# Attention stage: window mask moved into the score accumulation on TensorE, and the first layer norm's final scaling moved from VectorE to GpSimd

A Trainium2 kernel in raw Bass, reviewed for correctness before it was run.

## The reference

~~~python
import numpy as np
import jax
import jax.numpy as jnp
def _softmax(x, axis=-1):
    return jax.nn.softmax(x, axis=axis)
def _gelu(x):
    return jax.nn.gelu(x, approximate=True)
def _silu(x):
    return jax.nn.silu(x)
def _sigmoid(x):
    return jax.nn.sigmoid(x)
def _layernorm(x, axis=-1, eps=1e-05):
    m = jnp.mean(x, axis=axis, keepdims=True)
    v = jnp.var(x, axis=axis, keepdims=True)
    return (x - m) / jnp.sqrt(v + eps)
def _scatter_add(tgt, idx, src, axis=0):
    return tgt.at[idx].add(src)
def _segment_sum(src, seg, n):
    return jax.ops.segment_sum(src, seg, n)
kernel_name = 'mk_seq_postln_d1_jaxref_r4_fe2dde'
def setup_inputs(seed: int=0):
    np.random.seed(seed)
    _w = jnp.asarray
    def _L0_attn_setup():
        import jax, jax.numpy as jnp
        import numpy as np
        import math
        NUM_HEADS = 16
        ATTN_WIDTH = 64
        key = jax.random.key(seed)
        ks = jax.random.split(key, 5)
        B, S, C, H = (2, 512, 256, 256)
        scale = 0.02
        return {'x': jax.random.normal(ks[0], (B, S, C), dtype=jnp.float32), 'Wq': jax.random.normal(ks[1], (C, H), dtype=jnp.float32) * scale, 'Wk': jax.random.normal(ks[2], (C, H), dtype=jnp.float32) * scale, 'Wv': jax.random.normal(ks[3], (C, H), dtype=jnp.float32) * scale, 'Wo': jax.random.normal(ks[4], (H, C), dtype=jnp.float32) * scale}
    _L0_attn_in = _L0_attn_setup()
    def _L0_ffn_setup():
        import jax, jax.numpy as jnp
        import numpy as np
        LATENT = 256
        LEAF_W = 64
        DEPTH = 4
        N_LEAVES = 2 ** DEPTH
        N_NODES = 2 ** DEPTH - 1
        B, S = (4, 512)
        def _fff_params(key, prefix):
            ks = jax.random.split(key, 4)
            d, h, l, n = (LATENT, LEAF_W, N_LEAVES, N_NODES)
            s_in = 1.0 / np.sqrt(d).astype(np.float32)
            s_h = 1.0 / np.sqrt(h).astype(np.float32)
            return {f'{prefix}_node_w': jax.random.normal(ks[0], (n, d), jnp.float32) * s_in, f'{prefix}_node_b': jax.random.normal(ks[1], (n,), jnp.float32) * s_in, f'{prefix}_w1': jax.random.normal(ks[2], (l, d, h), jnp.float32) * s_in, f'{prefix}_b1': jnp.zeros((l, h), jnp.float32), f'{prefix}_w2': jax.random.normal(ks[3], (l, h, d), jnp.float32) * s_h, f'{prefix}_b2': jnp.zeros((l, d), jnp.float32)}
        def _fff(x, node_w, node_b, w1, b1, w2, b2):
            Bx, Sx, D = x.shape
            xf = x.reshape(-1, D)
            N = xf.shape[0]
            cur = jnp.zeros((N,), jnp.int32)
            for _ in range(DEPTH):
                pw = node_w[cur]
                score = jnp.einsum('nd,nd->n', xf, pw) + node_b[cur]
                cur = 2 * cur + 1 + (score >= 0).astype(jnp.int32)
            leaf = cur - N_NODES
            sel = jax.nn.one_hot(leaf, N_LEAVES, dtype=xf.dtype)
            hidden_all = jax.nn.relu(jnp.einsum('nd,ldh->lnh', xf, w1) + b1[:, None, :])
            hidden = hidden_all * sel.T[:, :, None]
            out = jnp.einsum('lnh,lho->no', hidden, w2) + sel @ b2
            return out.reshape(Bx, Sx, D)
        key = jax.random.key(seed)
        kx, kq, kk, kv = jax.random.split(key, 4)
        inp = {'x': jax.random.normal(kx, (B, S, LATENT), jnp.float32)}
        inp.update(_fff_params(kq, 'q'))
        inp.update(_fff_params(kk, 'k'))
        inp.update(_fff_params(kv, 'v'))
        return inp
    _L0_ffn_in = _L0_ffn_setup()
    _d = {'L0_attn_x': _L0_attn_in['x'], 'L0_attn_Wq': _L0_attn_in['Wq'], 'L0_attn_Wk': _L0_attn_in['Wk'], 'L0_attn_Wv': _L0_attn_in['Wv'], 'L0_attn_Wo': _L0_attn_in['Wo'], 'L0_ffn_q_node_w': _L0_ffn_in['q_node_w'], 'L0_ffn_q_node_b': _L0_ffn_in['q_node_b'], 'L0_ffn_q_w1': _L0_ffn_in['q_w1'], 'L0_ffn_q_b1': _L0_ffn_in['q_b1'], 'L0_ffn_q_w2': _L0_ffn_in['q_w2'], 'L0_ffn_q_b2': _L0_ffn_in['q_b2'], 'L0_ffn_k_node_w': _L0_ffn_in['k_node_w'], 'L0_ffn_k_node_b': _L0_ffn_in['k_node_b'], 'L0_ffn_k_w1': _L0_ffn_in['k_w1'], 'L0_ffn_k_b1': _L0_ffn_in['k_b1'], 'L0_ffn_k_w2': _L0_ffn_in['k_w2'], 'L0_ffn_k_b2': _L0_ffn_in['k_b2'], 'L0_ffn_v_node_w': _L0_ffn_in['v_node_w'], 'L0_ffn_v_node_b': _L0_ffn_in['v_node_b'], 'L0_ffn_v_w1': _L0_ffn_in['v_w1'], 'L0_ffn_v_b1': _L0_ffn_in['v_b1'], 'L0_ffn_v_w2': _L0_ffn_in['v_w2'], 'L0_ffn_v_b2': _L0_ffn_in['v_b2']}
    _x0 = _d['L0_attn_x']
    _d['L0_attn_x'] = jax.random.normal(jax.random.fold_in(jax.random.key(seed), 1), (8, 1024, 256), dtype=_x0.dtype)
    del _x0
    return _d
def reference(L0_attn_x, L0_attn_Wq, L0_attn_Wk, L0_attn_Wv, L0_attn_Wo, L0_ffn_q_node_w, L0_ffn_q_node_b, L0_ffn_q_w1, L0_ffn_q_b1, L0_ffn_q_w2, L0_ffn_q_b2, L0_ffn_k_node_w, L0_ffn_k_node_b, L0_ffn_k_w1, L0_ffn_k_b1, L0_ffn_k_w2, L0_ffn_k_b2, L0_ffn_v_node_w, L0_ffn_v_node_b, L0_ffn_v_w1, L0_ffn_v_b1, L0_ffn_v_w2, L0_ffn_v_b2):
    def _L0_attn_ref(x, Wq, Wk, Wv, Wo):
        import jax, jax.numpy as jnp
        import numpy as np
        import math
        NUM_HEADS = 16
        ATTN_WIDTH = 64
        B, S, C = x.shape
        H = NUM_HEADS
        dh = Wq.shape[1] // H
        def split_heads(t):
            return t.reshape(B, S, H, dh).transpose(0, 2, 1, 3)
        q = split_heads(x @ Wq)
        k = split_heads(x @ Wk)
        v = split_heads(x @ Wv)
        scores = jnp.einsum('bhqd,bhkd->bhqk', q, k) / math.sqrt(dh)
        scores = jnp.exp(scores - jnp.max(scores, axis=-1, keepdims=True))
        i = jnp.arange(S)[:, None]
        j = jnp.arange(S)[None, :]
        d = j - i
        half = ATTN_WIDTH // 2
        mask = (d <= half - 1) & (d >= -half)
        scores = jnp.where(mask, scores, 0.0)
        weights = jax.nn.softmax(scores, axis=-1)
        out = jnp.einsum('bhqk,bhkd->bhqd', weights, v)
        out = out.transpose(0, 2, 1, 3).reshape(B, S, H * dh)
        return out @ Wo
    def _L0_ffn_ref(x, q_node_w, q_node_b, q_w1, q_b1, q_w2, q_b2, k_node_w, k_node_b, k_w1, k_b1, k_w2, k_b2, v_node_w, v_node_b, v_w1, v_b1, v_w2, v_b2):
        import jax, jax.numpy as jnp
        import numpy as np
        LATENT = 256
        LEAF_W = 64
        DEPTH = 4
        N_LEAVES = 2 ** DEPTH
        N_NODES = 2 ** DEPTH - 1
        B, S = (4, 512)
        def _fff_params(key, prefix):
            ks = jax.random.split(key, 4)
            d, h, l, n = (LATENT, LEAF_W, N_LEAVES, N_NODES)
            s_in = 1.0 / np.sqrt(d).astype(np.float32)
            s_h = 1.0 / np.sqrt(h).astype(np.float32)
            return {f'{prefix}_node_w': jax.random.normal(ks[0], (n, d), jnp.float32) * s_in, f'{prefix}_node_b': jax.random.normal(ks[1], (n,), jnp.float32) * s_in, f'{prefix}_w1': jax.random.normal(ks[2], (l, d, h), jnp.float32) * s_in, f'{prefix}_b1': jnp.zeros((l, h), jnp.float32), f'{prefix}_w2': jax.random.normal(ks[3], (l, h, d), jnp.float32) * s_h, f'{prefix}_b2': jnp.zeros((l, d), jnp.float32)}
        def _fff(x, node_w, node_b, w1, b1, w2, b2):
            Bx, Sx, D = x.shape
            xf = x.reshape(-1, D)
            N = xf.shape[0]
            cur = jnp.zeros((N,), jnp.int32)
            for _ in range(DEPTH):
                pw = node_w[cur]
                score = jnp.einsum('nd,nd->n', xf, pw) + node_b[cur]
                cur = 2 * cur + 1 + (score >= 0).astype(jnp.int32)
            leaf = cur - N_NODES
            sel = jax.nn.one_hot(leaf, N_LEAVES, dtype=xf.dtype)
            hidden_all = jax.nn.relu(jnp.einsum('nd,ldh->lnh', xf, w1) + b1[:, None, :])
            hidden = hidden_all * sel.T[:, :, None]
            out = jnp.einsum('lnh,lho->no', hidden, w2) + sel @ b2
            return out.reshape(Bx, Sx, D)
        q = _fff(x, q_node_w, q_node_b, q_w1, q_b1, q_w2, q_b2)
        k = _fff(x, k_node_w, k_node_b, k_w1, k_b1, k_w2, k_b2)
        v = _fff(x, v_node_w, v_node_b, v_w1, v_b1, v_w2, v_b2)
        scale = 1.0 / np.sqrt(LATENT).astype(np.float32)
        attn = jax.nn.softmax(jnp.einsum('bqd,bkd->bqk', q, k) * scale, axis=-1)
        return jnp.einsum('bqk,bkd->bqd', attn, v)
    x = L0_attn_x
    x = _layernorm(x + _L0_attn_ref(x, L0_attn_Wq, L0_attn_Wk, L0_attn_Wv, L0_attn_Wo), axis=-1)
    x = _layernorm(x + _L0_ffn_ref(x, L0_ffn_q_node_w, L0_ffn_q_node_b, L0_ffn_q_w1, L0_ffn_q_b1, L0_ffn_q_w2, L0_ffn_q_b2, L0_ffn_k_node_w, L0_ffn_k_node_b, L0_ffn_k_w1, L0_ffn_k_b1, L0_ffn_k_w2, L0_ffn_k_b2, L0_ffn_v_node_w, L0_ffn_v_node_b, L0_ffn_v_w1, L0_ffn_v_b1, L0_ffn_v_w2, L0_ffn_v_b2), axis=-1)
    return x
_drawn_inputs = setup_inputs
def setup_inputs(seed=0):
    import zlib
    import numpy as np
    out = dict(_drawn_inputs(seed))
    spreads = {'L0_ffn_q_b1': (0.0, 0.8),
     'L0_ffn_q_b2': (0.0, 0.8),
     'L0_ffn_k_b1': (0.0, 0.8),
     'L0_ffn_k_b2': (0.0, 0.8),
     'L0_ffn_v_b1': (0.0, 0.628),
     'L0_ffn_v_b2': (0.0, 0.324)}
    factors = {'L0_attn_Wq': 8.0,
     'L0_attn_Wk': 8.0,
     'L0_attn_Wv': 8.0,
     'L0_attn_Wo': 8.0,
     'L0_ffn_q_node_w': 4.778,
     'L0_ffn_q_node_b': 8.0,
     'L0_ffn_q_w1': 5.577,
     'L0_ffn_q_w2': 4.635,
     'L0_ffn_k_node_w': 4.694,
     'L0_ffn_k_node_b': 8.0,
     'L0_ffn_k_w1': 5.46,
     'L0_ffn_k_w2': 4.635,
     'L0_ffn_v_node_b': 4.153}
    for name, (base, spread) in spreads.items():
        noise = np.random.default_rng([zlib.crc32(name.encode()), seed]).standard_normal(out[name].shape)
        drawn = base * np.exp(spread * noise) if base else spread * noise
        out[name] = jnp.asarray(drawn.astype(out[name].dtype))
    for name, factor in factors.items():
        out[name] = (out[name] * factor).astype(out[name].dtype)
    return out
~~~

## The kernel before

This version passed the check below.

Parts that the change does not touch are left out, as marked.

~~~python
from contextlib import ExitStack
import concourse.bass as bass
from concourse import mybir
from concourse.alu_op_type import AluOpType as ALU
ACT = mybir.ActivationFunctionType
F32 = mybir.dt.float32
F32R = mybir.dt.float32r
BF16 = mybir.dt.bfloat16
P = 128
LN_EPS = 1e-5
B, S, C = 8, 1024, 256
HEADS, DH = 16, 16
WIN = 64
HALO = WIN // 2
QT = S // P
NBLK = S // WIN
GH = 8
DV = DH + 1
XPAD = HALO + S + (P - HALO)
VT = XPAD // P
KPAD = HALO + S + HALO
STEPS = GH * QT
SPLIT_ROWS = 6 * DH
ROWS = SPLIT_ROWS + 3
JOBS = {
    0: ["m", "V0", "V1", "T0", "T1", "q0", "q1", "k0", "k1", "d0", "V2", "V3", "V4", "S0", "X0", "X1"],
    1: ["m", "X2", "X3", "q0", "T0", "T1", "q1", "k0", "k1", "d0", "O0", "O1", "O2", "O3"],
}
PROJ = "qkd"
WIN_LAG, TOTAL_LAG, PAIR_LAG = 9, 18, 19
EXP_LAGS = 10, 11
WEIGHT_LAG = 12
PV_LAGS = 15, 16
STACK_INC = 16 * 6
def present(kind, b, g):
    u = 2 * b + g
    return {
        "m": 1 <= u <= 2 * B,
        "T": 2 <= u <= 2 * B + 1,
        "q": 0 <= u + 1 < 2 * B, "k": 0 <= u + 1 < 2 * B, "d": 0 <= u + 1 < 2 * B,
        "X": b + 1 < B,
        "V": 0 <= b < B, "S": 0 <= b < B,
# ... lines 43 to 58 left out
ALL_JOBS = "mTqkXVSO"
SPLIT_JOBS = "mTqkX"
# ... lines 61 to 68 left out
        eng.wait_ge(sem, value)
        alone(eng)
def window_attention(nc, x, w_q, w_k, w_v, w_o, x1):
    with ExitStack() as ctx:
        def sb(name, shape, dt=F32):
            return ctx.enter_context(nc.sbuf_tensor(name, shape, dt))
        def psum(name, shape):
            return ctx.enter_context(nc.psum_tensor(name, shape, F32))
        def sem(name):
            return ctx.enter_context(nc.semaphore(name))
        ident = sb("ident", [P, P])
        ones = sb("ones", [P, 1])
        window = sb("window", [P, WIN])
        neg_half = sb("neg_half", [P, QT])
        w_hi = sb("w_hi", [P, 4, 2, C], F32R)
        w_lo = sb("w_lo", [P, 4, 2, C], F32R)
        x_in = sb("x_in", [P, QT, C])
        xt_hi = sb("xt_hi", [P, 2, XPAD], F32R)
        xt_lo = sb("xt_lo", [P, 2, XPAD], F32R)
        q_parts = sb("q_parts", [P, 4, S], BF16)
        k_parts = sb("k_parts", [P, 4, S], BF16)
        d_parts = sb("d_parts", [P, 4, S // 2], BF16)
        k_diff = d_parts[:, 2:4, :].rearrange("p a s -> p (a s)").bitcast(F32)
        rest = sb("rest", [P, S // 2])
        q_stack = [sb(f"q_stack{g}", [P, GH, S], BF16) for g in (0, 1)]
# ... lines 94 to 134 left out
        s_twice = sem("proj_part_copied")
        s_mmid = sem("max_mid")
        s_mparts = sem("max_parts")
        s_mrow = sem("max_rows_stored")
        s_stack = [sem(f"stack_loaded{h}") for h in range(GH)]
        s_diff = sem("diff_scores")
        s_half = sem("half_scores")
        s_above = sem("above_ready")
        s_max = sem("row_max_done")
        s_win = sem("window_scores")
        s_e1 = sem("first_exp")
        s_e2 = sem("second_exp")
        s_less = sem("window_exp_less_one")
        s_ww = sem("window_weights")
        s_pv = sem("pv_done")
        s_tot = sem("totals")
        s_inv = sem("inverse")
        s_att = sem("attention_pair")
        s_vsum1 = sem("v_sum_copied")
        s_vwin = [sem(f"v_win_loaded{g}") for g in (0, 1)]
        s_stats = sem("stats_ready")
        s_mv = sem("mean_var_ready")
        s_veps = sem("var_eps_ready")
        s_rstd = sem("rstd_ready")
        s_norm = sem("x1_ready")
        s_store = sem("x1_stored")
        block = ctx.enter_context(nc.Block())
        def x_tiles(t, b):
            return t[bass.ds(b, 1), :, :].rearrange("o (t p) c -> p (o t) c", p=P)
        def batches(eng, unit):
            unit(-1, 0)
            unit(-1, 1)
            unit(0, 0)
            unit(0, 1)
            unit(1, 0)
            unit(1, 1)
            with eng.Fori(2, B - 1) as b:
# ... lines 172 to 176 left out
            unit(B, 1)
        def has(b, lo, hi):
            return (lo <= b < hi) if isinstance(b, int) else lo <= 2 and hi > 6
        def has_scores(b):
# ... lines 181 to 195 left out
                    continue
                drain = 3 if isinstance(b, int) and u - age == 2 * B - 1 and lag >= PV_LAGS[0] else 0
                for h in range(GH):
                    if QT * h + lag + drain == step + STEPS * (age - 1):
                        yield u - age, (g - age) % 2, h
        @block.sync
        def _(sp):
            for i, w in enumerate((w_q, w_k, w_v, w_o)):
                sp.dma_start(w_raw[:, i], w.rearrange("(a p) n -> p a n", p=P)).then_inc(s_w, 16)
            def unit(b, g):
                u = 2 * b + g
                if g == 1 and has(b, -1, 0):
                    wait_alone(sp, s_const, 17)
                if g == 0 and has(b, -1, 0):
                    sp.dma_start(x_in[:], x_tiles(x, 0)).then_inc(s_x, 16)
                if g == 0 and has(b, 2, B + 1):
                    store(b - 2)
                    wait_alone(sp, s_store, 16 * (b - 1))
                if g == 0 and has(b, 0, B - 1):
                    wait_alone(sp, s_jmm, before(ALL_JOBS, b, 0, 0))
                    sp.dma_start(x_in[:], x_tiles(x, b + 1)).then_inc(s_x, 16)
                if g == 1 and has(b, 0, B):
                    values(b, 1)
                if g == 1 and isinstance(b, int) and b == B:
                    residual(b)
# ... lines 221 to 237 left out
            def load_stack(b, g, h):
# ... lines 239 to 247 left out
                for parts, stack, cols in ((q_parts, q_stack[n], slice(0, S)),
# ... lines 249 to 254 left out
                    for i, src in enumerate(sources):
                        sp.dma_start(stack[half * i:half * i + half, h, cols], src).then_inc(s_stack[h], 16)
            def store(b):
                wait_alone(sp, s_norm, QT * (b + 1))
                sp.dma_start(x_tiles(x1, b), y[:]).then_inc(s_store, 16)
            batches(sp, unit)
            store(B - 1)
            wait_alone(sp, s_store, 16 * B)
        @block.gpsimd
        def _(pool):
            n = 0
            def const(ins):
                nonlocal n
                n += 1
                ins.then_inc(s_const, 1)
            const(nc.gpsimd.memset(ident[:], 0.0))
            const(nc.gpsimd.memset(window[:], 1.0))
            pool.wait_ge(s_const, 2)
            const(nc.gpsimd.affine_select(out=ident[:], in_=ident[:], compare_op=ALU.not_equal, fill=1.0,
                                          base=0, pattern=[[-1, P]], channel_multiplier=1))
            const(nc.gpsimd.affine_select(out=window[:], in_=window[:], compare_op=ALU.is_ge, fill=0.0,
                                          base=0, pattern=[[-1, WIN]], channel_multiplier=1))
            pool.wait_ge(s_const, 4)
            const(nc.gpsimd.affine_select(out=window[:], in_=window[:], compare_op=ALU.is_ge, fill=0.0,
                                          base=WIN - 1, pattern=[[1, WIN]], channel_multiplier=-1))
            const(nc.gpsimd.memset(ones[:], 1.0))
            const(nc.gpsimd.memset(neg_half[:], -0.5))
            for g in (0, 1):
                const(nc.gpsimd.memset(k_stack[g][0:ROWS, :, 0:HALO], 0.0))
                const(nc.gpsimd.memset(k_stack[g][0:ROWS, :, HALO + S:KPAD], 0.0))
            pool.wait_ge(s_const, 11)
            for g in (0, 1):
                const(nc.gpsimd.memset(k_stack[g][SPLIT_ROWS:ROWS, :, HALO:HALO + S], 1.0))
            pool.wait_ge(s_const, 13)
            const(nc.gpsimd.memset(v_tiles[:, :, :, DH:DV], 1.0))
            pool.wait_ge(s_const, 14)
            const(nc.gpsimd.memset(v_tiles[0:HALO, 0, :, DH:DV], 0.0))
            pool.wait_ge(s_const, 15)
            const(nc.gpsimd.memset(v_tiles[HALO:64, VT - 1, :, DH:DV], 0.0))
            assert n == 16
            pool.wait_ge(s_const, 16)
            nc.gpsimd.memset(v_tiles[64:P, VT - 1, :, DH:DV], 0.0).then_inc(s_const, 1)
            pool.wait_ge(s_const, 17)
            def unit(b, g):
                u = 2 * b + g
                if g == 0 and has(b, 2, B + 1):
                    spread(b - 2)
                for s in range(STEPS):
                    for j, kind, i in jobs(b, g, s, 3):
                        if kind == "m":
                            pool.wait_ge(s_jdone, before(ALL_JOBS, b, g, j) + 1)
                            wait(pool, s_mrow, 48 * (u - 1))
                            alone(pool)
                            nc.gpsimd.tensor_copy(m_parts[:, 1, :], m_rest[:]).then_inc(s_mmid, 1)
                            pool.wait_ge(s_mmid, u)
                            nc.gpsimd.tensor_tensor(m_parts[:, 2, :], m_rest[:], m_parts[:, 1, :],
                                                    ALU.subtract).then_inc(s_mparts, 1)
                            pool.wait_ge(s_mparts, u)
                            wait(pool, s_win, GH * (u - 2))
# ... lines 314 to 318 left out
                        if kind in PROJ:
                            k = before(PROJ, b, g, j)
                            parts = {"q": q_parts, "k": k_parts, "d": d_parts}[kind]
                            low = 3 if kind == "q" else 1
                            cols = slice(512 * i, 512 * i + 512)
                            pool.wait_ge(s_mid, k + 1)
                            nc.gpsimd.tensor_tensor(parts[:, low, cols], rest[:], parts[:, 2, cols],
                                                    ALU.subtract).then_inc(s_parts, 1)
                            copy, of = (0, 1) if kind == "q" else (3, 2)
                            nc.gpsimd.tensor_copy(parts[:, copy, cols], parts[:, of, cols]).then_inc(s_twice, 1)
                    for w, o, h in late(b, g, s, WEIGHT_LAG):
                        weights(GH * w + h, h)
                    for w, o, h in late(b, g, s, PAIR_LAG):
                        if h % 2:
                            pair(b, g, w, h // 2)
                    if s == QT * (GH - 1) + PAIR_LAG - STEPS and g == 1 and has(b, 0, B):
                        pool.wait_ge(s_jdone, before(ALL_JOBS, b, 1, 0))
                        wait(pool, s_tot, 2 * GH * b)
                        alone(pool)
                        nc.gpsimd.tensor_copy(v_sum[1][:], v_sum[0][:, GH:HEADS, :]).then_inc(s_vsum1, 1)
            def pair(b, g, w, p):
                k = 4 * w + p
                pool.wait_ge(s_inv, k + 1)
                if p == 0:
                    wait(pool, s_jdone, before(ALL_JOBS, b, g, JOBS[g].index("T1") + 1))
                t = total[:, p % 2].rearrange("p (a q) d -> p a q d", a=2)
                r = inv[:, p % 2].rearrange("p (a q) -> p a q", a=2).unsqueeze(3).to_broadcast([P, 2, QT, DH])
                dst = att[:, :, 32 * p:32 * p + 32].rearrange("p q (a d) -> p a q d", a=2)
                for a in (0, 1):
                    ins = nc.gpsimd.tensor_tensor(dst[:, a], t[:, a, :, 0:DH], r[:, a], ALU.mult)
                ins.then_inc(s_att, 1)
            def spread(b):
                pool.wait_ge(s_mv, QT * (b + 1))
                alone(pool)
                nc.gpsimd.tensor_scalar(var_eps[:], mean_var[:, :, 1], LN_EPS, None, ALU.add).then_inc(s_veps, 1)
                pool.wait_ge(s_veps, b + 1)
                nc.gpsimd.tensor_tensor(rstd[:], var_eps[:], neg_half[:], ALU.pow).then_inc(s_rstd, 1)
            def weights(k, h):
                wait_alone(pool, s_e2, k + 1)
                nc.gpsimd.tensor_scalar(w_win[:, h % 2], w_win[:, h % 2], -1.0, None, ALU.add).then_inc(s_less, 1)
                wait_alone(pool, s_less, k + 1)
                nc.gpsimd.tensor_tensor(
                    w_win[:, h % 2].rearrange("p (i j) -> p i j", j=WIN),
                    w_win[:, h % 2].rearrange("p (i j) -> p i j", j=WIN),
                    window[:].unsqueeze(1).to_broadcast([P, NBLK, WIN]), ALU.mult).then_inc(s_ww, 1)
            batches(pool, unit)
            spread(B - 1)
        @block.tensor
        def _(pe):
            pe.wait_ge(s_const, 3)
            def three(out, l_hi, l_lo, r_hi, r_lo, first, last):
                for n, (l, r) in enumerate(((l_hi, r_hi), (l_lo, r_hi), (l_hi, r_lo))):
                    ins = nc.tensor.matmul(out, l, r, start=first and n == 0, stop=last and n == 2)
                return ins
            def job(b, g, j, kind, i, part):
                u = 2 * b + g
                if part == 0:
                    wait(pe, s_jdone, before(ALL_JOBS, b, g, j))
                    if JOBS[g][j - 1] == "d0":
                        wait(pe, s_kdiff, before("d", b, g, j))
# ... lines 379 to 412 left out
                if kind == "O":
                    q = 2 * i + part
                    for c in (0, 1):
                        cols = slice(P * q, P * q + P)
                        ins = three(p_job[:, C * (q % 2):C * (q % 2) + C], at_hi[:, c, cols],
                                    at_lo[:, c, cols], w_hi[:, 3, c, :], w_lo[:, 3, c, :], c == 0, c == 1)
                if part == 1:
                    ins.then_inc(s_jmm, 1)
            def unit(b, g):
                cur = has_scores(b)
                u = 2 * b + g
                if g == 1 and has(b, -1, 0):
                    pe.wait_ge(s_wlo, 4)
                    pe.wait_ge(s_whi, 4)
                for s in range(STEPS):
                    if cur:
                        if s == 0:
                            scores(u, g, 0, s_diff)
                        if s + 1 < STEPS:
                            scores(u, g, s + 1, s_diff)
                        scores(u, g, s, s_half)
                    for part in (0, 1):
                        for j, kind, i in jobs(b, g, s, part):
                            if kind != "d":
                                job(b, g, j, kind, i, part)
# ... lines 438 to 442 left out
            def scores(u, g, s, which):
# ... lines 444 to 446 left out
                if which is s_diff:
# ... lines 448 to 450 left out
                    nc.tensor.matmul(p_diff[s % 2][:], qs, d_stack[0:SPLIT_ROWS, h, :],
                                     start=True, stop=True).then_inc(s_diff, 1)
                else:
                    wait(pe, s_max, k - 1)
                    nc.tensor.matmul(p_half[s % 2][:], qs,
                                     k_stack[g][0:SPLIT_ROWS, h, HALO + S // 2:HALO + S],
                                     start=True, stop=True).then_inc(s_half, 1)
            def window_scores(w, o, h):
                k = GH * w + h
                if h == 0:
                    pe.wait_ge(s_mrow, 48 * (w + 1))
                wait(pe, s_e2, k)
                for i in range(NBLK):
                    cols = slice(WIN * i, WIN * i + WIN)
                    ins = nc.tensor.matmul(p_win[:, cols], k_stack[o][0:ROWS, h, WIN * i:WIN * i + P],
                                           q_stack[o][0:ROWS, h, cols], start=True, stop=True)
                ins.then_inc(s_win, 1)
            def weighted_values(w, o, h, part):
                k = GH * w + h
                if part == 0:
                    pe.wait_ge(s_ww, k + 1)
                if h == 0:
                    pe.wait_ge(s_vwin[o], 24 * (w - o) + 48)
                if part == 0:
                    wait(pe, s_tot, k)
                for t in range(QT // 2 * part, QT // 2 * part + QT // 2):
                    ins = nc.tensor.matmul(p_pv[:, 2 * DV * t:2 * DV * t + 2 * DV].rearrange("p (n d) -> p n d", n=2),
                                           w_win[:, h % 2, P * t:P * t + P],
# ... lines 479 to 483 left out
        def _(act):
# ... lines 485 to 545 left out
            def exponential(k, h, again):
                if again:
                    act.wait_ge(s_e1, k + 1)
                    wait(act, s_pv, k - 1)
                    nc.scalar.activation(w_win[:, h % 2], p_win[:], ACT.Exp).then_inc(s_e2, 1)
                else:
                    act.wait_ge(s_win, k + 1)
                    nc.scalar.activation(p_win[:], p_win[:], ACT.Exp, scale=DH ** -0.5).then_inc(s_e1, 1)
            batches(act, unit)
        @block.vector
        def _(dve):
# ... lines 557 to 561 left out
            for w in range(4):
                dve.wait_ge(s_whi, w + 1)
                nc.vector.tensor_tensor(w_lo[:, w], w_raw[:, w], w_hi[:, w].bitcast(F32),
                                        ALU.subtract).then_inc(s_wlo, 1)
            def job(b, g, j, kind, i):
                u = 2 * b + g
                if kind == "d":
                    dve.wait_ge(s_dhi, before("d", b, g, j) + 1)
                    dve.wait_ge(s_parts, before(PROJ, b, g, j))
                    nc.vector.tensor_tensor(rest[:], k_diff, d_parts[:, 0, :], ALU.subtract).then_inc(s_drest, 1)
                elif kind in SPLIT_JOBS:
                    dve.wait_ge(s_jact, before(SPLIT_JOBS, b, g, j) + 1)
                else:
                    dve.wait_ge(s_jmm, before(ALL_JOBS, b, g, j) + 1)
                if kind == "m":
                    wait(dve, s_mparts, u - 1)
                    nc.vector.scalar_tensor_tensor(m_rest[:], p_job[0:64, 0:P], -1.0, m_parts[:, 0, :],
                                                   ALU.mult, ALU.subtract).then_inc(s_jdone, 1)
                if kind == "T":
                    nc.vector.tensor_tensor(at_lo[:, g, 512 * i:512 * i + 512], p_job[:],
                                            at_hi[:, g, 512 * i:512 * i + 512].bitcast(F32),
                                            ALU.subtract).then_inc(s_jdone, 1)
                if kind == "X":
                    at = HALO + 512 * (i % 2)
                    nc.vector.tensor_tensor(xt_lo[:, i // 2, at:at + 512], p_job[:],
                                            xt_hi[:, i // 2, at:at + 512].bitcast(F32),
                                            ALU.subtract).then_inc(s_jdone, 1)
                if kind in "qk":
                    if kind == "k" and i == 0:
# ... lines 591 to 593 left out
                    nc.vector.tensor_tensor(rest[:], p_job[:], parts[:, int(kind == "q"), 512 * i:512 * i + 512],
                                            ALU.subtract).then_inc(s_jdone, 1)
                    if kind == "k" and i == 1:
                        nc.vector.tensor_tensor(k_diff, k_diff, p_job[:], ALU.subtract).then_inc(s_kdiff, 1)
                if kind == "S":
                    wait(dve, s_vsum1, b)
                    nc.vector.tensor_copy(v_sum[0][:, :, 0:DH],
                                          p_job[:, 0:C].rearrange("p (h d) -> p h d", d=DH)).then_inc(s_jdone, 1)
                if kind == "O":
                    if i == 0:
                        dve.wait_ge(s_xres, 16 * b)
                    nc.vector.tensor_tensor(y[:, 2 * i:2 * i + 2].rearrange("p t c -> p (t c)"), p_job[:],
                                            y[:, 2 * i:2 * i + 2].rearrange("p t c -> p (t c)"),
                                            ALU.add).then_inc(s_jdone, 1)
                    for q in range(2 * i, 2 * i + 2):
                        dve.wait_ge(s_jdone, before(ALL_JOBS, b, g, j) + 1)
                        nc.vector.bn_stats(stats[:, q], y[:, q]).then_inc(s_stats, 1)
                    for q in range(2 * i, 2 * i + 2):
                        dve.wait_ge(s_stats, QT * (b - 1) + q + 1)
                        alone(dve)
                        nc.vector.bn_aggr(mean_var[:, q], stats[:, q]).then_inc(s_mv, 1)
            def normalise(b, q):
                dve.wait_ge(s_rstd, b + 1)
                nc.vector.tensor_scalar(y[:, q], y[:, q], mean_var[:, q, 0:1], rstd[:, q:q + 1],
                                        ALU.subtract, ALU.mult).then_inc(s_norm, 1)
            def unit(b, g):
                cur = has_scores(b)
                u = 2 * b + g
                for s in range(STEPS):
                    h, q = s // QT, s % QT
                    if cur:
                        k = STEPS * u + s
                        dve.wait_ge(s_above, k + 1)
                        dve.wait_ge(s_half, k + 1)
                        alone(dve)
                        nc.vector.tensor_tensor_reduce(
                            out=above[:, s % 4], in0=p_half[s % 2][:], in1=above[:, s % 4], scale=1.0, scalar=-3.0e38,
                            op0=ALU.add, op1=ALU.max, accum_out=row_max[g][:, s:s + 1]).then_inc(s_max, 1)
                    if g == 0 and has(b, 2, B + 1) and 1 <= s <= QT:
                        normalise(b - 2, s - 1)
                    for j, kind, i in jobs(b, g, s, 2):
                        if kind != "V":
                            job(b, g, j, kind, i)
                    for w, o, hh in late(b, g, s, TOTAL_LAG):
                        totals(b, w, o, hh)
                    for w, o, hh in late(b, g, s, PAIR_LAG):
                        if hh % 2:
                            k = GH * w + hh
                            dve.wait_ge(s_tot, k + 1)
                            nc.vector.reciprocal(inv[:, hh // 2 % 2],
                                                 total[:, hh // 2 % 2, :, DH]).then_inc(s_inv, 1)
            def totals(b, w, o, h):
# ... lines 646 to 650 left out
                    dve.wait_ge(s_jdone, before(ALL_JOBS, b, 1, 0))
                if h == 0 and o == 1:
                    dve.wait_ge(s_vsum1, b)
                bank = p_pv[:, 0:2 * QT * DV].rearrange("p (q n d) -> p q n d", n=2, d=DV)
                for n in (0, 1):
                    rows = slice(64 * n, 64 * n + 64)
                    ins = nc.vector.tensor_tensor(total[rows, h // 2 % 2, QT * (h % 2):QT * (h % 2) + QT, :],
                                                  bank[rows, :, n, :],
                                                  v_sum[o][rows, h, :].unsqueeze(1).to_broadcast([64, QT, DV]),
                                                  ALU.add)
                ins.then_inc(s_tot, 1)
            batches(dve, unit)
            for q in range(QT):
                normalise(B - 1, q)
NETS = 3
LEAVES, LEAF_W = 16, 64
NODES = LEAVES - 1
NODE_PAD = 16
NCOL = NETS * LEAVES
TILE = 256
N_TILES = (B * S + LEAVES * (TILE - 1)) // TILE
TAB = 48
STRIDE = B * S + TILE
SPARE = LEAVES * STRIDE
IN_ROWS = SPARE + TILE
OUT_ROWS = N_TILES * TILE
THRESHOLDS = B * S // TILE
TREE = 8
PICK = 4
SETUP = 10
PIECES = 6
ITEMS = [(n, i) for n in range(NETS) for i in range(N_TILES)]
LAST = len(ITEMS)
STEPS2 = B * QT
QK_JOBS = 8
QK_FIRST = 2 * N_TILES + 12
QK_EVERY = 4
X_TILES = 6
Y_TILES = 3
LEAD = 4
GROUP = 16
def leaf_attention(nc, x1, nets, out):
    with ExitStack() as ctx:
        def sb(name, shape, dt=F32):
            return ctx.enter_context(nc.sbuf_tensor(name, shape, dt))
        def psum(name, shape):
            return ctx.enter_context(nc.psum_tensor(name, shape, F32))
        def sem(name):
            return ctx.enter_context(nc.semaphore(name))
        xs = [nc.dram_tensor(f"sorted_x{n}", (IN_ROWS, C), F32).ap() for n in range(NETS)]
        ys = [nc.dram_tensor(f"sorted_y{n}", (OUT_ROWS, C), F32).ap() for n in range(NETS)]
        SLOT = 69632
# ... lines 703 to 852 left out
        TAB_ZERO = 2
        TAB_NET = [TAB_ZERO + 10 + 8 * (n + 1) for n in range(NETS)]
# ... lines 855 to 888 left out
        def _(sp):
# ... lines 890 to 896 left out
            def weights(n):
# ... lines 898 to 905 left out
                for r in (0, 32):
                    sp.dma_start(w1[s][r:r + 1, :, 4, :].bitcast(F32), c1.unsqueeze(0)).then_inc(s_wl[n], 16)
                sp.dma_start(b2[s][:], c2.rearrange("l c -> (l c)").partition_broadcast(P)).then_inc(s_wl[n], 16)
            weights(0)
# ... lines 910 to 949 left out
            for g in range(STEPS2 + 2):
# ... lines 951 to 953 left out
                if g >= 2:
                    sp.wait_ge(s_norm, g - 1)
                    sp.dma_start(tile_rows(out, g - 2), y[:, (g - 2) % 4]).then_inc(s_store[(g - 2) % 4], 16)
            for i in range(4):
                sp.wait_ge(s_store[i], 16 * STEPS2 // 4)
        @block.gpsimd
        def _(pool):
            nc.gpsimd.memset(ident[:], 0.0).then_inc(s_set, 1)
            nc.gpsimd.memset(earlier[:], 1.0).then_inc(s_set, 1)
            nc.gpsimd.memset(node_raw[:], 0.0).then_inc(s_set, 1)
# ... lines 964 to 979 left out
            def scatter(n, b, rows, done):
                for t in range(QT):
                    where = slot[:, b, NETS * t + n:NETS * t + n + 1]
                    pool.indirect_dma_start(xs[n][:, :], bass.IndirectOffsetOnAxis(ap=where, axis=0),
                                            rows[:, t, :], None, bounds_check=IN_ROWS - 1).then_inc(done, 16)
            def again(k):
                b = k % B
# ... lines 987 to 1017 left out
            for g in range(STEPS2):
# ... lines 1019 to 1027 left out
                nc.gpsimd.tensor_scalar(var_eps[:, g % 2:g % 2 + 1], mean_var[:, g % 2, 1:2], LN_EPS, None,
                                        ALU.add).then_inc(s_veps, 1)
                pool.wait_ge(s_veps, g + 1)
                nc.gpsimd.tensor_tensor(rstd[:, g % 2:g % 2 + 1], var_eps[:, g % 2:g % 2 + 1], neg_half[:],
                                        ALU.pow).then_inc(s_rstd, 1)
        @block.tensor
        def _(pe):
# ... lines 1035 to 1310 left out
        def _(dve):
# ... lines 1312 to 1314 left out
            dve.wait_ge(s_small, 16 * 2 * NETS)
            nc.vector.tensor_scalar(node_b[:], node_b[:], -1.0, None, ALU.mult).then_inc(s_nb, 1)
            dve.wait_ge(s_nhi, 1)
            nc.vector.tensor_tensor(node_lo[:].rearrange("p c n -> p (c n)"), p_rank[:, 0:96],
                                    node_hi[:].rearrange("p c n -> p (c n)").bitcast(F32),
                                    ALU.subtract).then_inc(s_nlo, 1)
            def lows(b):
                for i in range(4):
# ... lines 1323 to 1325 left out
                    nc.vector.tensor_tensor(xt_lo[:, :, cols], p_x[k % 2][:].rearrange("p (c n) -> p c n", c=2),
                                            xt_hi[:, :, cols].bitcast(F32), ALU.subtract).then_inc(s_rlo, 1)
            def tree(b):
                dve.wait_ge(s_rn, b + 1)
                if b == 0:
                    dve.wait_ge(s_nb, 1)
                nc.vector.tensor_tensor(
                    go[:].rearrange("p (t n) k -> p t (n k)", n=NETS),
                    p_node[:, 0:48 * QT].rearrange("p (t k) -> p t k", t=QT),
                    node_b[:].rearrange("p n k -> p (n k)").unsqueeze(1).to_broadcast([P, QT, 48]),
                    ALU.is_ge).then_inc(s_go, 1)
                dve.wait_ge(s_go, b + 1)
                n = 1 + TREE * b
                def branch(parent, nodes, child):
                    nonlocal n
                    nc.vector.tensor_tensor(child[:, :, 1::2], parent, go[:, :, nodes], ALU.mult).then_inc(s_tree, 1)
                    n = n + 1
                    dve.wait_ge(s_tree, n)
                    nc.vector.tensor_tensor(child[:, :, 0::2], parent, child[:, :, 1::2],
                                            ALU.subtract).then_inc(s_tree, 1)
                    n = n + 1
                    dve.wait_ge(s_tree, n)
                nc.vector.tensor_copy(level1[:, :, 1:2], go[:, :, 0:1]).then_inc(s_tree, 1)
                nc.vector.tensor_scalar(level1[:, :, 0:1], go[:, :, 0:1], -1.0, 1.0,
                                        ALU.mult, ALU.add).then_inc(s_tree, 1)
                n = n + 2
                dve.wait_ge(s_tree, n)
# ... lines 1353 to 1355 left out
            def slots(b):
# ... lines 1357 to 1362 left out
                nc.vector.tensor_tensor(rows, p_rank[:, 0:QT * NCOL].rearrange("p (t k) -> p t k", t=QT),
                                        known.unsqueeze(1).to_broadcast([P, QT, NCOL]), ALU.add).then_inc(s_pick, 1)
                dve.wait_ge(s_pick, k + 1)
                nc.vector.tensor_tensor(next_row[:], known, p_rank[:, QT * NCOL:(QT + 1) * NCOL],
                                        ALU.add).then_inc(s_pick, 1)
                nc.vector.tensor_tensor(row[:], row[:], sel[:, b, 0:QT * NETS, :], ALU.mult).then_inc(s_pick, 1)
                dve.wait_ge(s_pick, k + 3)
                nc.vector.tensor_reduce(slot_f[:, b], row[:], mybir.AxisListType.X, ALU.add).then_inc(s_pick, 1)
                dve.wait_ge(s_pick, k + 4)
                nc.vector.tensor_copy(slot[:, b, :], slot_f[:, b]).then_inc(s_slot, 1)
            def piece(n, k):
                dve.wait_ge(s_whi[n], k + 1)
                hi, lo = weight_piece(n, k)
                nc.vector.tensor_tensor(lo, lo.bitcast(F32), hi.bitcast(F32), ALU.subtract).then_inc(s_wlo[n], 1)
                if k < 4:
                    ls = slice(4 * k, 4 * k + 4)
                    dve.wait_ge(s_bhi[n], 2 * k + 2)
                    nc.vector.tensor_tensor(w1[n % 2][32:33, ls, 4, :], w1[n % 2][32:33, ls, 4, :].bitcast(F32),
                                            b1_hi[32:33].bitcast(F32), ALU.subtract).then_inc(s_blo[n], 1)
            lows(0)
            tree(0)
# ... lines 1384 to 1447 left out
            def tile_lo(j):
                dve.wait_ge(s_fhi, j + 1)
                nc.vector.tensor_tensor(xt2_lo[:, j % 2].rearrange("p c n -> p (c n)"), p_one[j % 2][:],
                                        xt2_hi[:, j % 2].rearrange("p c n -> p (c n)").bitcast(F32),
                                        ALU.subtract).then_inc(s_flo, 1)
            def hidden(j):
                dve.wait_ge(s_hhi, j + 1)
                rows = slice(0, LEAF_W)
                nc.vector.scalar_tensor_tensor(hid[LEAF_W:P, j % 2], p_hid[j % 2][rows], 0.0,
                                               hid[rows, j % 2].bitcast(F32), ALU.max,
                                               ALU.subtract).then_inc(s_hlo, 1)
            def evacuate(j):
                n, i = ITEMS[j]
# ... lines 1461 to 1465 left out
                nc.vector.tensor_tensor(yo[:, j % 3], p_y[j % 2].rearrange("p (t c) -> p t c", t=2),
                                        b2[n % 2][:, bass.ds(leaf * C, C)].unsqueeze(1).to_broadcast([P, 2, C]),
                                        ALU.add).then_inc(s_ev, 1)
            def qk_part(b, r):
                net, _, cols = job_part(b, r)
                dve.wait_ge(s_qhi, QK_JOBS * b + r + 1)
                nc.vector.tensor_tensor(qk_lo[b % 2][:, net, :, cols], p_qk[:].rearrange("p (c n) -> p c n", c=2),
                                        qk_hi[b % 2][:, net, :, cols].bitcast(F32), ALU.subtract).then_inc(s_qlo, 1)
            def val_part(b, half):
                dve.wait_ge(s_vhi, 2 * b + half + 1)
                ts = slice(4 * half, 4 * half + 4)
                nc.vector.tensor_tensor(val_lo[b % 2][:, ts], raw[b % 2][:, 2, ts], val_hi[b % 2][:, ts].bitcast(F32),
                                        ALU.subtract).then_inc(s_vlo, 1)
            tile_lo(0)
            tile_lo(1)
# ... lines 1481 to 1493 left out
            for half in (0, 1):
                val_part(0, half)
            def normalise(g):
                dve.wait_ge(s_rstd, g + 1)
                nc.vector.tensor_scalar(y[:, g % 4], y[:, g % 4], mean_var[:, g % 2, 0:1], rstd[:, g % 2:g % 2 + 1],
                                        ALU.subtract, ALU.mult).then_inc(s_norm, 1)
            for g in range(STEPS2 + 3):
                if 1 <= g <= STEPS2:
# ... lines 1502 to 1504 left out
                if g < STEPS2:
# ... lines 1506 to 1509 left out
                    nc.vector.tensor_scalar(neg_top[:, g % 2:g % 2 + 1], top[:, g % 2:g % 2 + 1],
                                            -(C ** -0.5), None, ALU.mult).then_inc(s_ntop, 1)
                if 1 <= g <= STEPS2:
                    for j in (0, 1):
# ... lines 1514 to 1538 left out
def kernel(**inputs):
# ... lines 1540 to 1544 left out
    for name in _IN1 + _IN2:
        a = np.ascontiguousarray(inputs[name])
        arrays[f"in_{name}"] = a
        aps[name] = nc.dram_tensor(f"in_{name}", a.shape, mybir.dt.from_np(a.dtype), kind="ExternalInput").ap()
    x1 = nc.dram_tensor("x1", (B, S, C), F32).ap()
    out = nc.dram_tensor("out_0", (B, S, C), F32, kind="ExternalOutput").ap()
# ... lines 1551 to 1554 left out
~~~

## The change

The window mask becomes an additive bias. A bf16 identity matmul first writes 0 inside the window and about -30000 outside into each p_win bank, and the score matmuls accumulate on top, so the first exponential gives exactly 0 outside and exp(0) - 1 removes those weights. This drops the full-width mask multiply from GpSimd. The freed GpSimd time takes over the normalisation of y, as a subtract and a multiply per row tile, which unloads VectorE.

~~~diff
--- before.py
+++ after.py
@@ -26,8 +26,9 @@
     0: ["m", "V0", "V1", "T0", "T1", "q0", "q1", "k0", "k1", "d0", "V2", "V3", "V4", "S0", "X0", "X1"],
     1: ["m", "X2", "X3", "q0", "T0", "T1", "q1", "k0", "k1", "d0", "O0", "O1", "O2", "O3"],
 }
 PROJ = "qkd"
+OUTSIDE = -30000.0
 WIN_LAG, TOTAL_LAG, PAIR_LAG = 9, 18, 19
 EXP_LAGS = 10, 11
 WEIGHT_LAG = 12
 PV_LAGS = 15, 16
@@ -77,9 +78,10 @@
         def sem(name):
             return ctx.enter_context(nc.semaphore(name))
         ident = sb("ident", [P, P])
         ones = sb("ones", [P, 1])
-        window = sb("window", [P, WIN])
+        ident_b = sb("ident_b", [P, P], BF16)
+        outside = sb("outside", [P, WIN], BF16)
         neg_half = sb("neg_half", [P, QT])
         w_hi = sb("w_hi", [P, 4, 2, C], F32R)
         w_lo = sb("w_lo", [P, 4, 2, C], F32R)
         x_in = sb("x_in", [P, QT, C])
@@ -143,9 +145,8 @@
         s_max = sem("row_max_done")
         s_win = sem("window_scores")
         s_e1 = sem("first_exp")
         s_e2 = sem("second_exp")
-        s_less = sem("window_exp_less_one")
         s_ww = sem("window_weights")
         s_pv = sem("pv_done")
         s_tot = sem("totals")
         s_inv = sem("inverse")
@@ -155,8 +156,9 @@
         s_stats = sem("stats_ready")
         s_mv = sem("mean_var_ready")
         s_veps = sem("var_eps_ready")
         s_rstd = sem("rstd_ready")
+        s_centre = sem("x1_less_mean")
         s_norm = sem("x1_ready")
         s_store = sem("x1_stored")
         block = ctx.enter_context(nc.Block())
         def x_tiles(t, b):
@@ -204,9 +206,9 @@
                 sp.dma_start(w_raw[:, i], w.rearrange("(a p) n -> p a n", p=P)).then_inc(s_w, 16)
             def unit(b, g):
                 u = 2 * b + g
                 if g == 1 and has(b, -1, 0):
-                    wait_alone(sp, s_const, 17)
+                    wait_alone(sp, s_const, 18)
                 if g == 0 and has(b, -1, 0):
                     sp.dma_start(x_in[:], x_tiles(x, 0)).then_inc(s_x, 16)
                 if g == 0 and has(b, 2, B + 1):
                     store(b - 2)
@@ -267,16 +269,16 @@
                 nonlocal n
                 n += 1
                 ins.then_inc(s_const, 1)
             const(nc.gpsimd.memset(ident[:], 0.0))
-            const(nc.gpsimd.memset(window[:], 1.0))
+            const(nc.gpsimd.memset(outside[:], 0.0))
             pool.wait_ge(s_const, 2)
             const(nc.gpsimd.affine_select(out=ident[:], in_=ident[:], compare_op=ALU.not_equal, fill=1.0,
                                           base=0, pattern=[[-1, P]], channel_multiplier=1))
-            const(nc.gpsimd.affine_select(out=window[:], in_=window[:], compare_op=ALU.is_ge, fill=0.0,
+            const(nc.gpsimd.affine_select(out=outside[:], in_=outside[:], compare_op=ALU.is_ge, fill=OUTSIDE,
                                           base=0, pattern=[[-1, WIN]], channel_multiplier=1))
             pool.wait_ge(s_const, 4)
-            const(nc.gpsimd.affine_select(out=window[:], in_=window[:], compare_op=ALU.is_ge, fill=0.0,
+            const(nc.gpsimd.affine_select(out=outside[:], in_=outside[:], compare_op=ALU.is_ge, fill=OUTSIDE,
                                           base=WIN - 1, pattern=[[1, WIN]], channel_multiplier=-1))
             const(nc.gpsimd.memset(ones[:], 1.0))
             const(nc.gpsimd.memset(neg_half[:], -0.5))
             for g in (0, 1):
@@ -290,12 +292,13 @@
             pool.wait_ge(s_const, 14)
             const(nc.gpsimd.memset(v_tiles[0:HALO, 0, :, DH:DV], 0.0))
             pool.wait_ge(s_const, 15)
             const(nc.gpsimd.memset(v_tiles[HALO:64, VT - 1, :, DH:DV], 0.0))
-            assert n == 16
-            pool.wait_ge(s_const, 16)
+            const(nc.gpsimd.tensor_copy(ident_b[:], ident[:]))
+            assert n == 17
+            pool.wait_ge(s_const, 17)
             nc.gpsimd.memset(v_tiles[64:P, VT - 1, :, DH:DV], 0.0).then_inc(s_const, 1)
-            pool.wait_ge(s_const, 17)
+            pool.wait_ge(s_const, 18)
             def unit(b, g):
                 u = 2 * b + g
                 if g == 0 and has(b, 2, B + 1):
                     spread(b - 2)
@@ -330,8 +333,10 @@
                         weights(GH * w + h, h)
                     for w, o, h in late(b, g, s, PAIR_LAG):
                         if h % 2:
                             pair(b, g, w, h // 2)
+                    if g == 0 and has(b, 2, B + 1) and 4 <= s < 4 + QT:
+                        normalise(b - 2, s - 4)
                     if s == QT * (GH - 1) + PAIR_LAG - STEPS and g == 1 and has(b, 0, B):
                         pool.wait_ge(s_jdone, before(ALL_JOBS, b, 1, 0))
                         wait(pool, s_tot, 2 * GH * b)
                         alone(pool)
@@ -352,18 +357,23 @@
                 alone(pool)
                 nc.gpsimd.tensor_scalar(var_eps[:], mean_var[:, :, 1], LN_EPS, None, ALU.add).then_inc(s_veps, 1)
                 pool.wait_ge(s_veps, b + 1)
                 nc.gpsimd.tensor_tensor(rstd[:], var_eps[:], neg_half[:], ALU.pow).then_inc(s_rstd, 1)
+            def normalise(b, q):
+                if q == 0:
+                    wait_alone(pool, s_rstd, b + 1)
+                row_mean = mean_var[:, q, 0:1].to_broadcast([P, C])
+                nc.gpsimd.tensor_tensor(y[:, q], y[:, q], row_mean, ALU.subtract).then_inc(s_centre, 1)
+                wait_alone(pool, s_centre, QT * b + q + 1)
+                nc.gpsimd.tensor_tensor(y[:, q], y[:, q], rstd[:, q:q + 1].to_broadcast([P, C]),
+                                        ALU.mult).then_inc(s_norm, 1)
             def weights(k, h):
                 wait_alone(pool, s_e2, k + 1)
-                nc.gpsimd.tensor_scalar(w_win[:, h % 2], w_win[:, h % 2], -1.0, None, ALU.add).then_inc(s_less, 1)
-                wait_alone(pool, s_less, k + 1)
-                nc.gpsimd.tensor_tensor(
-                    w_win[:, h % 2].rearrange("p (i j) -> p i j", j=WIN),
-                    w_win[:, h % 2].rearrange("p (i j) -> p i j", j=WIN),
-                    window[:].unsqueeze(1).to_broadcast([P, NBLK, WIN]), ALU.mult).then_inc(s_ww, 1)
+                nc.gpsimd.tensor_scalar(w_win[:, h % 2], w_win[:, h % 2], -1.0, None, ALU.add).then_inc(s_ww, 1)
             batches(pool, unit)
             spread(B - 1)
+            for q in range(QT):
+                normalise(B - 1, q)
         @block.tensor
         def _(pe):
             pe.wait_ge(s_const, 3)
             def three(out, l_hi, l_lo, r_hi, r_lo, first, last):
@@ -421,8 +431,9 @@
             def unit(b, g):
                 cur = has_scores(b)
                 u = 2 * b + g
                 if g == 1 and has(b, -1, 0):
+                    pe.wait_ge(s_const, 17)
                     pe.wait_ge(s_wlo, 4)
                     pe.wait_ge(s_whi, 4)
                 for s in range(STEPS):
                     if cur:
@@ -461,10 +472,15 @@
                     pe.wait_ge(s_mrow, 48 * (w + 1))
                 wait(pe, s_e2, k)
                 for i in range(NBLK):
                     cols = slice(WIN * i, WIN * i + WIN)
+                    if i % 8 == 0:
+                        bank = p_win[:, 64 * i:64 * i + 512].rearrange("p (i j) -> p i j", j=WIN)
+                        nc.tensor.matmul(bank, ident_b[:], outside[:].unsqueeze(1).to_broadcast([P, 8, WIN]),
+                                         start=True, stop=False, skip_group_check=True)
                     ins = nc.tensor.matmul(p_win[:, cols], k_stack[o][0:ROWS, h, WIN * i:WIN * i + P],
-                                           q_stack[o][0:ROWS, h, cols], start=True, stop=True)
+                                           q_stack[o][0:ROWS, h, cols], start=False, stop=i % 8 == 7,
+                                           skip_group_check=True)
                 ins.then_inc(s_win, 1)
             def weighted_values(w, o, h, part):
                 k = GH * w + h
                 if part == 0:
@@ -611,12 +627,8 @@
                     for q in range(2 * i, 2 * i + 2):
                         dve.wait_ge(s_stats, QT * (b - 1) + q + 1)
                         alone(dve)
                         nc.vector.bn_aggr(mean_var[:, q], stats[:, q]).then_inc(s_mv, 1)
-            def normalise(b, q):
-                dve.wait_ge(s_rstd, b + 1)
-                nc.vector.tensor_scalar(y[:, q], y[:, q], mean_var[:, q, 0:1], rstd[:, q:q + 1],
-                                        ALU.subtract, ALU.mult).then_inc(s_norm, 1)
             def unit(b, g):
                 cur = has_scores(b)
                 u = 2 * b + g
                 for s in range(STEPS):
@@ -628,10 +640,8 @@
                         alone(dve)
                         nc.vector.tensor_tensor_reduce(
                             out=above[:, s % 4], in0=p_half[s % 2][:], in1=above[:, s % 4], scale=1.0, scalar=-3.0e38,
                             op0=ALU.add, op1=ALU.max, accum_out=row_max[g][:, s:s + 1]).then_inc(s_max, 1)
-                    if g == 0 and has(b, 2, B + 1) and 1 <= s <= QT:
-                        normalise(b - 2, s - 1)
                     for j, kind, i in jobs(b, g, s, 2):
                         if kind != "V":
                             job(b, g, j, kind, i)
                     for w, o, hh in late(b, g, s, TOTAL_LAG):
@@ -659,10 +669,8 @@
                                                   v_sum[o][rows, h, :].unsqueeze(1).to_broadcast([64, QT, DV]),
                                                   ALU.add)
                 ins.then_inc(s_tot, 1)
             batches(dve, unit)
-            for q in range(QT):
-                normalise(B - 1, q)
 NETS = 3
 LEAVES, LEAF_W = 16, 64
 NODES = LEAVES - 1
 NODE_PAD = 16
~~~

## The check

The check is the build for the chip, then a run in the instruction-level simulator with its race detector on. The run must end, and the outputs must be finite and agree with the reference within bounds. The ways it can end:

A. it passes
B. a data race: two accesses to the same memory (SBUF, PSUM or DRAM) that nothing orders, a PSUM bank conflict among them
C. a semaphore race: a wait that different increments can meet, or an increment or clear that is not ordered with a wait and can change what the wait sees
D. deadlock or hang: instructions wait on each other for ever, whether the build finds the cycle, the simulator stops, or the run times out
E. NaN or inf turns up in an output or on the way
F. wrong values: finite, but they differ from the reference by more than the check allows
G. a read of memory that was never written or still holds another tile's data, or an access out of bounds
H. the build refuses the kernel: no space, an operand or instruction that the hardware rules do not allow, or a check of the builder such as low-precision accumulation
I. the chip stops the program with an error

## The review, before the run

**Mask layout.** In block i, partition p is key 64i + p - 32 and column j is query 64i + j. The reference window is therefore 0 <= p - j <= 63. The two `affine_select` calls keep 0 where p - j >= 0 and 63 + j - p >= 0, and fill `OUTSIDE` elsewhere. `ident_b` as stationary operand reproduces `outside[p, j]`, the layout the old multiply used.

**Numerics.** -30000 becomes -29952 in bf16. Scores have the row maximum removed, so outside values stay near or below -29952. Scaled by 0.25 that is -7488, so exp gives 0, the second exp gives 1, and subtracting 1 gives 0. Inside the window 0 + s is s. Padded keys inside the window still meet zeroed value rows.

**PSUM bits.** p_win is 1024 fp32 columns, two banks. At i = 0 and i = 8 a `start=True` matmul covers all 512 columns and 128 partitions of one bank. Eight `start=False` matmuls then accumulate on disjoint columns. The Trainium skill's PSUM page says `first_mm` clears a whole bank's bits. Only the mask matmul sets it, so no block loses its bias. `wait(pe, s_e2, k)` precedes the mask matmul, so ACT has finished with the previous head.

**Constants.** Seven increments come before the k_stack pads. The four pads reach 11, the two one-fills 13, the three v_tiles writes 16 and the `ident_b` copy 17, matching `assert n == 17`. The 18th follows `pool.wait_ge(s_const, 17)`, so PE's wait for 17 needs the copy. SP was raised to 18. The copy reads `ident` long after its own increment was awaited.

**w_win.** `s_e2` orders exp before the subtraction, and `s_ww` now sits on that subtraction. PE waits `s_ww, k + 1`. Reuse is still held by `s_pv`.

**Normalise.** Pool waits `s_mv` at QT*(b+1) in `spread`, which covers the y add, bn_stats and bn_aggr. `s_rstd` is waited at q = 0, and `s_centre` at QT*b+q+1 separates subtract from multiply. Batches 0 to 6 run in units (2..8, 0) and batch 7 in the tail, giving 64 increments of `s_norm`, which the last `store` expects.

**mean_var reuse.** The reads are now on Pool and the next bn_aggr is on DVE. The order runs from `s_norm` to SP's store, then `s_store`, the residual load and `s_xres`, and then `dve.wait_ge(s_xres, 16 * b)`. The residual body is not shown, but it overwrites y and so must follow the store. The rewrite of rstd is ordered through the same chain and `s_mv`.

**Deadlock, the least trusted place.** SP's `store(b - 2)` now waits for Pool at step 11 of unit (b, 0).
- At step 11 Pool first runs the last `pair` (56 + 19 - 64 = 11). It needs DVE's reciprocal at step 11, hence PE's scores at step 11.
- PE at step 9 runs `window_scores` for h = 0 and waits `s_mrow`. If SP issued the row-max stores after `store`, this would close a cycle.
- Pool itself waits `s_mparts, u` and then `s_win, GH * (u - 2)` straight before the omitted lines. Those waits make sense only if Pool issues those DMAs, so SP is not in the loop.
- Stacks for unit u appear to be loaded in SP's unit u-1, and the x_in load serves late X jobs.
- Weights for the previous unit's h = 0 come at step 12, after the last normalise. No cycle is found.

**Build.** SBUF grows by a net 128 bytes per partition, and one semaphore replaces another. The broadcast operands are ordinary step-0 patterns. `skip_group_check` with `stop` on the last block of each bank is a coherent use.

What remains is hidden SP order, SBUF headroom and the group check.

A 0.80, B 0.04, C 0.01, D 0.06, E 0.01, F 0.03, G 0.01, H 0.04, I 0.00

Forecast: A

## The result

The version failed with a data race.

~~~text
RaceCondition: Serialization hazard (Pool instruction with Q7 core 0 writing SBUF partitions 32-47 then Pool instruction with Q7 core 2 writing SBUF partitions 32-47): the earlier instruction is Pool instruction #21 and engine Pool is only synchronized with Pool instructions through #20 when the current instruction issues; two Q7 cores both reading, or both writing, the same 16 SBUF partitions at the same time can corrupt data and hang the Pool engine (seen on trn2 hardware). Make the Pool engine wait for the earlier instruction's completion before it issues the current one.
Earlier instruction:
I-928 :  PL Memset wait:S[constants_step]>=15 out=[dt.float32@v_tiles_set+80528:[[2448, 32], [17, 16]]] mode=Const constant=0  update:S[constants_step]++1
Current instruction:
I-929 :  PL TensorCopy out=[dt.bfloat16@ident_b_set:[[128, 128], [1, 128]]] in=[dt.float32@ident_set:[[128, 128], [1, 128]]]  update:S[constants_step]++1
~~~

## The repair

A later version passed the same check. Against the failing version:

~~~diff
--- before.py
+++ after.py
@@ -287,18 +287,19 @@
             pool.wait_ge(s_const, 11)
             for g in (0, 1):
                 const(nc.gpsimd.memset(k_stack[g][SPLIT_ROWS:ROWS, :, HALO:HALO + S], 1.0))
             pool.wait_ge(s_const, 13)
             const(nc.gpsimd.memset(v_tiles[:, :, :, DH:DV], 1.0))
             pool.wait_ge(s_const, 14)
             const(nc.gpsimd.memset(v_tiles[0:HALO, 0, :, DH:DV], 0.0))
             pool.wait_ge(s_const, 15)
             const(nc.gpsimd.memset(v_tiles[HALO:64, VT - 1, :, DH:DV], 0.0))
+            pool.wait_ge(s_const, 16)
             const(nc.gpsimd.tensor_copy(ident_b[:], ident[:]))
             assert n == 17
             pool.wait_ge(s_const, 17)
             nc.gpsimd.memset(v_tiles[64:P, VT - 1, :, DH:DV], 0.0).then_inc(s_const, 1)
             pool.wait_ge(s_const, 18)
             def unit(b, g):
                 u = 2 * b + g
                 if g == 0 and has(b, 2, B + 1):
                     spread(b - 2)
~~~

## Why

**The two instructions.** The tool's pair is the second of the three partial memsets of `v_tiles` and the new copy directly behind it:

`const(nc.gpsimd.memset(v_tiles[HALO:64, VT - 1, :, DH:DV], 0.0))`
`const(nc.gpsimd.tensor_copy(ident_b[:], ident[:]))`

The printed offset confirms the first. VT is 1152 / 128 = 9, so a row of `v_tiles` holds 9 * 16 * 17 = 2448 elements. Then 80528 = 32 * 2448 + 8 * 272 + 16, which is partition 32, tile 8, column `DH`. The memset therefore covers partitions 32 to 63.

**Cores, not bytes.** The two instructions write different tensors and share no byte. What they share is a group of 16 partitions written by different Q7 cores. The message says core 0 writes partitions 32-47 for the memset and core 2 writes them for the copy.

So the checker counts cores from an instruction's start partition. An instruction that starts at 32 gives its first 16 partitions to core 0. One that starts at 0 gives partitions 32-47 to core 2. By the same count, partitions 48-63 belong to core 1 and then to core 3.

**No wait between them.** By `const`, the increments are: 5 through the second `affine_select` on `outside`, 7 after `ones` and `neg_half`, 11 after four pads, 13 after two one-fills, 14 and 15 for two `v_tiles` memsets, and 16 for the memset in question. That memset carries `wait:S[constants_step]>=15`, which covers only the instructions before it. The copy carries no wait.

The Trainium skill's GPSIMD page says that consecutive Pool instructions are no barrier between cores: a core goes on to the next instruction when its own share is done. By the count above, core 2 has no share of a 32-partition memset, so it may write `ident_b` rows 32-47 while core 0 still writes those partitions of `v_tiles`. Hence "only synchronized with Pool instructions through #20", while the memset is #21.

**Why the version before passed.** There, `pool.wait_ge(s_const, 16)` followed the memset at once. The change put the copy in front of that wait and raised the wait to 17. The memset lost the wait that separated it from the next Pool instruction.

**The repair.** The one added line, `pool.wait_ge(s_const, 16)`, stands between the two. All 16 increments issued so far are needed to meet it, so it holds until the memset has completed. The GPSIMD page says that an instruction completes only when all eight cores have finished, with writes landed. This is real ordering, so it cures the hazard and does not merely silence the check. The wait for 17 behind the copy stays as it was.

**Unrelated parts.** The mask matmuls, `skip_group_check`, the move of `normalise` to Pool, `s_centre`, and the dropped `s_less` are the same in the version that passed. None of them caused this failure.

**Not settled.** The run does not show that the two writes would really overlap in time on a chip, or how often. The rule for assigning cores is read from this message for start partitions 0 and 32; for other starts it is inferred. Moving the copy elsewhere among the constants would need its own check and is not run.

## On a chip

By the tool's message it can fail there: two Q7 cores writing the same 16 partitions at once "can corrupt data and hang the Pool engine (seen on trn2 hardware)". The skill's GPSIMD page supports the missing order between cores, but its own warning concerns stale reads, so the harm from disjoint writes rests on the message alone. How often it would happen in this kernel is not shown.

## The review in hindsight

The forecast was A, with 0.04 on B. The gap is in **Constants**, whose last sentence is true in itself: "The copy reads `ident` long after its own increment was awaited." The paragraph checks only the copy's input and the counts. In effect it assumes that two neighbouring Pool instructions without a common byte need no order, and it never asks which cores write which partitions.

The code gave a hint. `pool.wait_ge(s_const, 11)` stands between the k_stack pads and the one-fills, whose columns do not overlap. `pool.wait_ge(s_const, 13)` stands between a write to `k_stack` and a write to `v_tiles`. Neither wait is needed for bytes. Both fit a rule about cores, since the one-fills start at partition 96 (`SPLIT_ROWS`).

The new copy, starting at partition 0, directly followed a memset starting at partition 32, and the diff raised the wait of 16 that had stood there. Comparing start partitions of adjacent Pool instructions would have pointed at the pair, though that cores are counted from the start partition is read from the message and is not stated on the skill pages. The least trusted place was the deadlock over SP's `store`, which did not occur.

## What to carry to other kernels

When an instruction is inserted into a GpSimd sequence, compare its start partition with that of every Pool instruction not yet waited for, and with those behind it that issue before a wait on it. Different starts can put two Q7 cores on the same 16 partitions, both reading or both writing, and the checker refuses that even when the bytes are disjoint. A semaphore wait between instructions that share no data may be there for this reason, so before moving one or raising its value, find out what it separates. Correct semaphore totals do not by themselves show that each pair within the sequence is ordered.
